# Two-layer graph network: edge and node attention, then adjacency convolution

A Trainium2 kernel in raw Bass, and a series of changes to it. Each change is traced through the code, then its result is given.

The kernel normalises 4096 rows of 512 features, projects them into `gT_hi`/`gT_lo` and `s_hi`/`s_lo`, and then steps over 32 tiles of 128 rows, each in 8 chunks of 512 columns. Scores are symmetric, so a tile in super-row R computes chunks from R upward and loads the lower ones from `scores_dram`, where transposed chunks of earlier super-rows were stored. In one step the tensor engine makes score products, transposes and attention products. The vector engine masks scores with `penalty`, takes maxima and multiplies probabilities by the adjacency, while the scalar engine evacuates PSUM and takes exponentials. The five instruction streams are ordered only by counting semaphores such as `score_done`, `masked`, `probs_made` and `raw_made`. A last phase multiplies the transposed adjacency by the stored `y` tiles and writes the output.

## The inputs

The reference program's inputs, by name, type and shape:

~~~text
x: float32 [4096, 512]
adj: float32 [4096, 4096]
L0_gnn_weight: float32 [512, 512]
L0_gnn_bias: float32 [512]
L0_gnn_node_w: float32 [512, 1]
L0_gnn_edge_w: float32 [512, 512]
L1_gnn_weight: float32 [512, 512]
~~~

## The kernel

This version passes the check below. Parts that the changes do not touch are left out, as marked.

~~~python
from contextlib import ExitStack
import concourse.bass as bass
from concourse import mybir
import numpy as np
P = 128
N, D = 4096, 512
TILES = N // P
KD = D // P
CW = 512
CHUNKS = N // CW
BPC = CW // P
GT = 4
GROUPS = TILES // GT
EPS = 1e-5
NEG_BIG = -9000000000000000.0
H_SCALE = 64.0
W_SCALE = 64.0
G_SCALE = 8.0
S_SCALE = 16.0
P_SCALE = 256.0
Y_SCALE = 64.0
E_SCALE = G_SCALE * G_SCALE
SUPER = CW // P
SUPERS = TILES // SUPER
class Row:
    def __init__(self, R, s, par):
        self.R, self.s, self.par = R, s, par
        self.tile = s * 2 + (SUPER * R + par)
        self.last = isinstance(s, int) and self.tile == TILES - 1
        computed, moved = CHUNKS - R, CHUNKS - 1 - R
        self.computed0 = s * (2 * computed) + (sum(SUPER * (CHUNKS - r) for r in range(R)) + par * computed)
        self.moved0 = s * (2 * moved) + (sum(SUPER * (CHUNKS - 1 - r) for r in range(R)) + par * moved)
        self.moved_half = s * moved + sum(SUPER // 2 * (CHUNKS - 1 - r) for r in range(R))
        self.loaded_half = s * R + sum(SUPER // 2 * r for r in range(R))
    def score_bank(self, c):
        return (self.par * (CHUNKS - self.R) + c - self.R) % 2
    def moved_slot(self, c):
        return (self.par * (CHUNKS - 1 - self.R) + c - self.R - 1) % 2
    def moved_uses(self, c):
        return self.moved_half + (self.par * (CHUNKS - 1 - self.R) + c - self.R - 1) // 2
    def loaded_slot(self, c):
        return (self.par * self.R + c) % 2
    def loaded_uses(self, c):
        return self.loaded_half + (self.par * self.R + c) // 2
def wait_from(engine, semaphore, value):
    if isinstance(value, int) and value <= 0:
        return
    engine.wait_ge(semaphore, value)
def build_program(nc, x, adj, weight, bias, node_w, edge_w, weight1, out):
    f32, f16 = mybir.dt.float32, mybir.dt.float16
    ALU, ACT, AX = mybir.AluOpType, mybir.ActivationFunctionType, mybir.AxisListType
    adjT_dram = nc.dram_tensor("adjT_scratch", (TILES, P, N), f16, kind="Internal").ap()
    y_dram = nc.dram_tensor("y_scratch", (TILES, P, 2, D), f16, kind="Internal").ap()
    scores_dram = nc.dram_tensor("scores_scratch", (TILES, P, N), f32, kind="Internal").ap()
    x1_dram = nc.dram_tensor("x1_scratch", (TILES, P, D), f32, kind="Internal").ap()
    x_groups = x.rearrange("(g t p) d -> g p t d", t=GT, p=P)
    x_tiles = x.rearrange("(t p) d -> t p d", p=P)
    adj_tiles = adj.rearrange("(t p) n -> t p n", p=P)
    out_tiles = out.rearrange("(t p) d -> t p d", p=P)
    with ExitStack() as ctx:
        def sb(name, shape, dt):
            return ctx.enter_context(nc.sbuf_tensor(name, shape, dt))
        def sem(name):
            return ctx.enter_context(nc.semaphore(name))
        gT_hi = sb("gT_hi", [P, KD, N], f16)
        gT_lo = sb("gT_lo", [P, KD, N], f16)
        s_hi = sb("s_hi", [P, TILES, D], f16)
        s_lo = sb("s_lo", [P, TILES, D], f16)
        probs = sb("probs", [P, N], f32)
        adj_sb = sb("adj_sb", [P, 2, N], f32)
        w1_hl = sb("w1_hl", [P, 2, KD, D], f16)
        shared = sb("shared", [P, 8192], f16)
        g_cur = sb("g_cur", [P, 2, KD, P], f16)
        x_sb = sb("x_sb", [P, D], f32)
        scoresT_sb = sb("scoresT_sb", [P, 2, BPC, P], f32)
        loaded = sb("loaded", [P, 2, CW], f32)
        h1_sb = sb("h1_sb", [P, D], f32)
        h1T = sb("h1T", [P, 2, KD, P], f16)
        y_out = sb("y_out", [P, 2, D], f16)
        bias_sb = sb("bias_sb", [P, D], f32)
        ident = sb("ident", [P, P], f32)
        ones = sb("ones", [P, P], f32)
        half = sb("half", [P, GT], f32)
        node_f = sb("node_f", [P, KD], f32)
        node_hl = sb("node_hl", [P, 2, KD], f16)
        logits = sb("logits", [P, TILES], f32)
        node_att = sb("node_att", [P, TILES], f32)
        node_col = sb("node_col", [P, 1], f32)
        node_neg = sb("node_neg", [P, 1], f32)
        node_sum = sb("node_sum", [P, 1], f32)
        node_rec = sb("node_rec", [P, 1], f32)
        node_row = sb("node_row", [P, P], f32)
        stats = sb("stats", [P, GT, 6], f32)
        moments = sb("moments", [P, GT, 2], f32)
        var_eps = sb("var_eps", [P, GT], f32)
        rough = sb("rough", [P, GT], f32)
        newton = sb("newton", [P, GT], f32)
        rstd = sb("rstd", [P, GT], f32)
        chunk_max = sb("chunk_max", [P, CHUNKS], f32)
        row_max = sb("row_max", [P, 1], f32)
        neg_max = sb("neg_max", [P, 1], f32)
        chunk_sum = sb("chunk_sum", [P, 2, CHUNKS], f32)
        row_sum = sb("row_sum", [P, 1], f32)
        row_rec = sb("row_rec", [P, 1], f32)
        row_fac = sb("row_fac", [P, 1], f32)
        edge_hl = shared[:, 0:4096].rearrange("p (h k n) -> p h k n", h=2, k=KD)
        w_hl = shared[:, 4096:8192].rearrange("p (h k n) -> p h k n", h=2, k=KD)
        hT = probs[:, :].bitcast(f16).rearrange("p (s h k n) -> p s h k n", s=2, h=2, k=KD)
        xg = adj_sb[:, 0, :].rearrange("p (s t d) -> p s t d", s=2, t=GT)
        hg = adj_sb[:, 1, :].rearrange("p (s t d) -> p s t d", s=2, t=GT)
        stage_edge = s_lo[:, 24:32, :].rearrange("p a b -> p (a b)").bitcast(f32)
        stage_w = s_hi[:, 24:32, :].rearrange("p a b -> p (a b)").bitcast(f32)
# ... lines 113 to 125 left out
        banks = ctx.enter_context(nc.psum_tensor("banks", [P, 8, 512], f32))
# ... lines 127 to 198 left out
        Y_LOADS = [(0, 16), (16, 28), (28, 31), (31, 32)]
# ... lines 200 to 207 left out
        def steps(engine, step, unroll_last=False):
            for par in range(2):
                step(par, Row(0, 0, par))
            for par in range(2):
                step(2 + par, Row(0, 1, par))
            for R in range(1, SUPERS):
                if unroll_last and R == SUPERS - 1:
                    for s in range(SUPER // 2):
                        for par in range(2):
                            row = Row(R, s, par)
                            step(row.tile, row)
                else:
                    with engine.Fori(0, SUPER // 2) as s:
                        for par in range(2):
                            row = Row(R, s, par)
                            step(row.tile, row)
        def parts(i, row):
            if isinstance(i, int):
                return row is not None, 1 <= i <= TILES, i >= 2
            return True, True, True
        @block.sync
        def _(sp):
            sp.dma_start(xg[:, 0], x_groups[0]).then_inc(xg_in[0], 16)
            sp.dma_start(stage_edge.rearrange("p (k n) -> p k n", k=KD),
                         edge_w.rearrange("(k p) n -> p k n", p=P)).then_inc(edge_in, 16)
            sp.dma_start(xg[:, 1], x_groups[1]).then_inc(xg_in[1], 16)
            sp.dma_start(stage_w.rearrange("p (k n) -> p k n", k=KD),
                         weight.rearrange("(k p) n -> p k n", p=P)).then_inc(weight_in, 16)
            with nc.allow_non_contiguous_dma(reason="512 words, once"):
                sp.dma_start(node_f[:, :], node_w.rearrange("(k p) o -> p (k o)", p=P)).then_inc(node_in, 16)
            sp.dma_start(stage_w1.rearrange("p (k n) -> p k n", k=KD),
                         weight1.rearrange("(k p) n -> p k n", p=P)).then_inc(w1_in, 16)
            sp.dma_start(bias_sb[:, :], bias.rearrange("(o n) -> o n", o=1).to_broadcast((P, D))).then_inc(bias_in, 16)
            with sp.Fori(0, (GROUPS - 2) // 2) as s:
                for half_ in range(2):
                    g = s * 2 + half_
                    sp.wait_ge(h_made, g * GT + GT)
                    sp.dma_start(xg[:, half_], x_groups[bass.ds(g + 2, 1)].rearrange("o p t d -> (o p) t d")
                                 ).then_inc(xg_in[half_], 16)
            def load_adj(i, slot):
                for hf in range(2):
                    sp.dma_start(adj_sb[:, slot, hf * 2048:(hf + 1) * 2048],
                                 adj_tiles[bass.ds(i, 1), :, hf * 2048:(hf + 1) * 2048].rearrange("o p n -> (o p) n")
                                 ).then_inc(adj_in[slot][hf], 16)
            def load_x(i):
                sp.dma_start(x_sb[:, :], x_tiles[bass.ds(i, 1)].rearrange("o p d -> (o p) d")).then_inc(x_in, 16)
            sp.wait_ge(h_made, TILES)
            load_adj(0, 0)
            load_x(0)
            def load_scores(row, c):
                i = row.tile
                sp.wait_ge(masked, i * CHUNKS + (c - 1 if c >= 2 else 0))
                sp.dma_start(loaded[:, row.loaded_slot(c), :],
                             scores_dram[bass.ds(i, 1), :, c * CW:(c + 1) * CW].rearrange("o p n -> (o p) n")
                             ).then_inc(loaded_in[row.loaded_slot(c)], 16)
            def store_scoresT(row, c):
                slot = row.moved_slot(c)
                sp.wait_ge(scoresT_made, row.moved0 + c - row.R)
                sp.dma_start(scores_dram[c * BPC:(c + 1) * BPC, :, bass.ds(row.tile * P, P)].rearrange("b p n -> p b n"),
                             scoresT_sb[:, slot]).then_inc(scoresT_out[slot], 16)
            def store_y(y):
                sp.wait_ge(y_lo_made, y + 1)
                sp.dma_start(y_dram[bass.ds(y, 1)].rearrange("o p h d -> (o p) h d"), y_out[:, :, :]).then_inc(y_stored, 16)
            def step(i, row=None):
                scores, products, layer1 = parts(i, row)
                R = row.R if row else 0
                if scores and R:
                    for sl in range(2):
                        sp.wait_ge(scoresT_out[sl], 16 * sum(SUPER // 2 * (CHUNKS - 1 - r) for r in range(R)))
                    for c in range(min(R, 2)):
                        load_scores(row, c)
                if layer1:
                    sp.wait_ge(x1_made, i - 1)
                    sp.dma_start(x1_dram[bass.ds(i - 2, 1)].rearrange("o p d -> (o p) d"), x_sb[:, :]).then_inc(x1_out, 16)
                if scores:
                    if isinstance(i, int) and i == 0:
                        sp.wait_ge(hT_done, GROUPS * KD)
                        load_adj(1, 1)
                    elif not row.last:
                        sp.wait_ge(probs_made, i * CHUNKS)
                        sp.wait_ge(adjT_done, i * CHUNKS)
                        load_adj(i + 1, 1 - row.par)
                if layer1 and products:
                    sp.wait_ge(x1_out, (i - 1) * 16)
                    sp.wait_ge(h1_made, i - 1)
                    load_x(i - 1)
                for c in range(2, CHUNKS):
                    if c == CHUNKS - 1 and layer1:
                        store_y(i - 2)
                    if scores and c < R:
                        load_scores(row, c)
                    if scores and c > R + 1:
                        store_scoresT(row, c - 1)
                if scores and R < CHUNKS - 1:
                    store_scoresT(row, CHUNKS - 1)
            steps(sp, step, unroll_last=True)
            def load_y(n):
                a, b = Y_LOADS[n]
                for hl, to in ((0, y_hi), (1, y_lo)):
                    sp.dma_start(to[:, a:b, :], y_dram[a:b, :, hl, :].rearrange("j p d -> p j d")).then_inc(y_in[n], 16)
            def load_adjT(G, slot):
                sp.dma_start(adjT_grp[slot], adjT_dram[bass.ds(G * GT, GT)].rearrange("t p n -> p t n")).then_inc(adjT_in[slot], 16)
            def load_x1(G, slot):
                sp.dma_start(x1_grp[:, slot], x1_dram[bass.ds(G * GT, GT)].rearrange("t p d -> p t d")).then_inc(x1_in[slot], 16)
            sp.wait_ge(score_done, SUPER * sum(CHUNKS - R for R in range(SUPERS)))
            sp.wait_ge(y_stored, 28 * 16)
            load_y(0)
            load_y(1)
            sp.wait_ge(probs_made, TILES * CHUNKS)
            for sl in range(2):
                sp.wait_ge(adjT_out[sl], TILES * 2 * 16)
            load_adjT(0, 0)
            step(TILES)
            sp.wait_ge(y_stored, 31 * 16)
            load_y(2)
            sp.wait_ge(pT_done, TILES * CHUNKS)
            sp.wait_ge(x1_out, 31 * 16)
            load_x1(0, 0)
            load_x1(1, 1)
# ... lines 327 to 330 left out
            load_y(3)
            sp.wait_ge(x1_out, TILES * 16)
            def group(G, slot, ahead):
                if ahead:
                    sp.wait_ge(z_done, G * GT + GT)
                    load_adjT(G + 2, slot)
                for t in range(GT):
                    sp.wait_ge(out_made, G * GT + t + 1)
                    sp.dma_start(out_tiles[bass.ds(G * GT + t, 1)].rearrange("o p d -> (o p) d"),
                                 out_grp[:, slot, t]).then_inc(out_stored[slot], 16)
                if ahead:
                    load_x1(G + 2, slot)
# ... lines 343 to 347 left out
            for sl in range(2):
                sp.wait_ge(out_stored[sl], GROUPS // 2 * GT * 16)
        @block.gpsimd
        def _(pool):
# ... lines 352 to 362 left out
            def copy_g(i):
                for hl, src in ((0, gT_hi), (1, gT_lo)):
                    nc.gpsimd.tensor_copy(g_cur[:, hl], src[:, :, bass.ds(i * P, P)]).then_inc(g_cur_made, 1)
            pool.wait_ge(g_lo_made, GROUPS * KD)
            pool.wait_ge(g_hi_made, GROUPS * KD)
            copy_g(0)
            def step(i, row=None):
                scores, products, layer1 = parts(i, row)
                par = row.par if row else 0
                if layer1:
                    pool.wait_ge(var_made, i - 1 + GROUPS)
                    nc.gpsimd.tensor_tensor(rough[:, 0:1], var_eps[:, 0:1], half[:, 0:1], ALU.pow).then_inc(rough_made, 1)
                if products:
                    pool.wait_ge(x_in, i * 16)
                    nc.gpsimd.tensor_tensor(x_sb[:, :], x_sb[:, :], bias_sb[:, :], ALU.add).then_inc(xb_made, 1)
                if scores and not row.last:
                    pool.wait_ge(score_done, row.computed0 + CHUNKS - row.R)
                    copy_g(i + 1)
            steps(pool, step, unroll_last=True)
# ... lines 382 to 384 left out
        def _(act):
            def hi_of_weight(to, src, arrived):
                act.wait_ge(arrived, 16)
                nc.scalar.activation(to, src, ACT.Copy, scale=W_SCALE).then_inc(w_hi_made, 1)
            hi_of_weight(edge_hl[:, 0].rearrange("p k n -> p (k n)"), stage_edge, edge_in)
            hi_of_weight(w_hl[:, 0].rearrange("p k n -> p (k n)"), stage_w, weight_in)
            hi_of_weight(node_hl[:, 0], node_f[:, :], node_in)
            def hT_hi(g, k, slot):
                act.wait_ge(hT_done, g * KD + k + 1)
                wait_from(act, node_done, g - 1)
                nc.scalar.activation(hT[:, slot, 0, k], hT_ps[k % 2], ACT.Relu).then_inc(hT_hi_made, 1)
            def project(g, slot, ahead):
                for m in range(KD):
                    if ahead:
                        hT_hi(g + 1, m, 1 - slot)
                    act.wait_ge(g_done, g * KD + m + 1)
                    nc.scalar.activation(gT_hi[:, m, bass.ds(g * CW, CW)], g_ps[m % 2], ACT.Copy,
                                         scale=G_SCALE / (H_SCALE * W_SCALE)).then_inc(g_hi_made, 1)
                for t in range(GT):
                    act.wait_ge(s_done, g * GT + t + 1)
                    nc.scalar.activation(s_hi[:, bass.ds(g * GT + t, 1)].rearrange("p o d -> p (o d)"), s_ps[t % 2],
                                         ACT.Copy, scale=S_SCALE / (H_SCALE * W_SCALE)).then_inc(s_hi_made, 1)
# ... lines 407 to 410 left out
            with act.Fori(0, (GROUPS - 2) // 2) as s:
                project(s * 2 + 1, 1, True)
                project(s * 2 + 2, 0, True)
            project(GROUPS - 1, 1, False)
            def copy_scoresT(row, c):
                act.wait_ge(scoresT_done, row.moved0 + c - row.R)
                slot = row.moved_slot(c)
                wait_from(act, scoresT_out[slot], row.moved_uses(c) * 16)
                nc.scalar.activation(scoresT_sb[:, slot].rearrange("p b n -> p (b n)"), scoresT_ps,
                                     ACT.Copy).then_inc(scoresT_made, 1)
            def store_adjT(i, pair):
                act.wait_ge(adjT_made, i * CHUNKS + 2 * pair + 2)
                act.dma_start(adjT_dram[bass.ds(i, 1), :, pair * 1024:(pair + 1) * 1024].rearrange("o p n -> (o p) n"),
                              adjT_sb[:, pair % 2, :]).then_inc(adjT_out[pair % 2], 16)
            def step(i, row=None):
                scores, products, layer1 = parts(i, row)
                par = row.par if row else 0
                first = isinstance(i, int) and i == 0
                for c in range(CHUNKS):
                    if scores and c in (2, 4, 6):
                        store_adjT(i, c // 2 - 1)
                    if products:
                        n = (i - 1) * CHUNKS + c
                        act.wait_ge(pT_done, n + 1)
                        wait_from(act, att_done, n - 1)
                        nc.scalar.activation(pT_hi[:, c % 2].rearrange("p b n -> p (b n)"), pT_ps[c % 2], ACT.Copy,
                                             scale=P_SCALE).then_inc(pT_hi_made, 1)
                    if scores and c > row.R:
                        act.wait_ge(masked, i * CHUNKS + c + 1)
                        wait_from(act, scoresT_done, row.moved0 + c - row.R - 2)
                        nc.scalar.activation(raw[:, row.moved_slot(c), :], score_ps[row.score_bank(c)],
                                             ACT.Copy).then_inc(raw_made, 1)
                    if scores:
                        act.wait_ge(adjT_done, i * CHUNKS + c + 1)
                        if c % 2 == 0:
                            wait_from(act, adjT_out[(c // 2) % 2], (i * 2 + c // 4) * 16)
                        nc.scalar.activation(adjT_sb[:, (c // 2) % 2, (c % 2) * CW:(c % 2 + 1) * CW], adjT_ps,
                                             ACT.Copy).then_inc(adjT_made, 1)
                    if scores and c > row.R + 1:
                        copy_scoresT(row, c - 1)
                    if layer1 and c == 3:
                        act.wait_ge(h1T_done, i - 1)
                        nc.scalar.activation(h1T[:, 0].rearrange("p k n -> p (k n)"), h1T_ps, ACT.Relu).then_inc(h1T_hi_made, 1)
                    if layer1 and c == 6:
                        act.wait_ge(y_done, i - 1)
                        wait_from(act, y_stored, (i - 2) * 16)
                        nc.scalar.activation(y_out[:, 0], y_ps, ACT.Copy,
                                             scale=Y_SCALE / (H_SCALE * W_SCALE)).then_inc(y_hi_made, 1)
                    if first and c == 4:
                        act.wait_ge(node_step, 3)
                        nc.scalar.activation(node_att[:, :], logits[:, :], ACT.Exp, bias=node_neg[:, :],
                                             accum_out=node_sum[:, :]).then_inc(node_exp_made, 1)
                if scores:
                    store_adjT(i, CHUNKS // 2 - 1)
                    act.wait_ge(max_step, i * 2 + 2)
                    for c in range(CHUNKS):
                        piece = probs[:, c * CW:(c + 1) * CW]
# ... lines 468 to 474 left out
            def group(G, slot):
                for t in range(GT):
                    act.wait_ge(z_done, G * GT + t + 1)
                    nc.scalar.activation(out_grp[:, slot, t], banks[:, slot * GT + t, :], ACT.Relu,
                                         scale=1.0 / Y_SCALE).then_inc(relu_made, 1)
            group(0, 0)
            group(1, 1)
            with act.Fori(1, GROUPS // 2) as s:
                for slot in range(2):
                    act.wait_ge(out_stored[slot], s * GT * 16)
                    group(s * 2 + slot, slot)
        @block.vector
        def _(dve):
            def lo_of(to, src, scale, hi, made):
                nc.vector.scalar_tensor_tensor(out=to, in0=src, scalar=scale, in1=hi,
                                               op0=ALU.mult, op1=ALU.subtract).then_inc(made, 1)
            def newton_step(n, width):
                nc.vector.tensor_tensor(newton[:, 0:width], rough[:, 0:width], rough[:, 0:width], ALU.mult).then_inc(stats_made, 1)
                dve.wait_ge(stats_made, n + 1)
                nc.vector.tensor_tensor(newton[:, 0:width], newton[:, 0:width], var_eps[:, 0:width], ALU.mult).then_inc(stats_made, 1)
                dve.wait_ge(stats_made, n + 2)
                nc.vector.tensor_scalar(newton[:, 0:width], newton[:, 0:width], -0.5 * H_SCALE, 1.5 * H_SCALE,
                                        ALU.mult, ALU.add).then_inc(stats_made, 1)
                dve.wait_ge(stats_made, n + 3)
                nc.vector.tensor_tensor(rstd[:, 0:width], newton[:, 0:width], rough[:, 0:width], ALU.mult).then_inc(stats_made, 1)
                dve.wait_ge(stats_made, n + 4)
            GROUP_STATS = GT + 1 + 4
            def gather_stats(g, slot):
                for t in range(GT):
                    nc.vector.bn_stats(stats[:, t, :], xg[:, slot, t]).then_inc(stats_made, 1)
            def normalise(g, slot):
                base = g * GROUP_STATS
                for t in range(GT):
                    last = nc.vector.bn_aggr(moments[:, t, :], stats[:, t, :])
                last.then_inc(stats_made, 1)
                dve.wait_ge(stats_made, base + GT + 1)
                nc.vector.tensor_scalar(var_eps[:, :], moments[:, :, 1], EPS, None, ALU.add).then_inc(var_made, 1)
                dve.wait_ge(rough_made, g + 1)
                newton_step(base + GT + 1, GT)
                for t in range(GT):
                    nc.vector.tensor_scalar(hg[:, slot, t], xg[:, slot, t], moments[:, t, 0:1], rstd[:, t:t + 1],
                                            ALU.subtract, ALU.mult).then_inc(h_made, 1)
            def hT_lo(g, k, slot):
                dve.wait_ge(hT_hi_made, g * KD + k + 1)
                nc.vector.scalar_tensor_tensor(out=hT[:, slot, 1, k], in0=hT_ps[k % 2], scalar=0.0, in1=hT[:, slot, 0, k],
                                               op0=ALU.max, op1=ALU.subtract).then_inc(hT_lo_made, 1)
            def project(g, slot, ahead, x_count):
# ... lines 522 to 527 left out
                if x_count is not None:
                    dve.wait_ge(xg_in[slot], x_count)
                    dve.wait_ge(hT_done, g * KD + KD)
                    gather_stats(g + 2, slot)
                for t in range(GT):
# ... lines 533 to 560 left out
            normalise(1, 1)
            dve.wait_ge(w_hi_made, 4)
            lo_of(w1_hl[:, 1].rearrange("p k n -> p (k n)"), stage_w1, W_SCALE,
                  w1_hl[:, 0].rearrange("p k n -> p (k n)"), w_lo_made)
            project(0, 0, True, 32)
            with dve.Fori(0, (GROUPS - 4) // 2) as s:
                project(s * 2 + 1, 1, True, s * 16 + 32)
                project(s * 2 + 2, 0, True, s * 16 + 48)
            project(GROUPS - 3, 1, True, GROUPS // 2 * 16)
            project(GROUPS - 2, 0, True, None)
            project(GROUPS - 1, 1, False, None)
            dve.wait_ge(logits_made, GROUPS)
            nc.vector.tensor_reduce(out=node_col[:, :], in_=logits[:, :], axis=AX.X, op=ALU.max).then_inc(node_step, 1)
            dve.wait_ge(node_step, 1)
            nc.vector.tensor_scalar(node_row[:, :], ones[:, :], node_col[:, :], None, ALU.mult).then_inc(node_step, 1)
            def make_penalty(i, c, par):
                if c % 4 == 0:
                    dve.wait_ge(adj_in[par][c // 4], (i - par) * 8 + 16)
                wait_from(dve, masked, i * CHUNKS + c - 1)
                nc.vector.tensor_scalar(penalty[:, c % 2], adj_sb[:, par, c * CW:(c + 1) * CW], 0.0,
                                        NEG_BIG * E_SCALE, ALU.is_le, ALU.mult).then_inc(penalty_made, 1)
            def wait_for_scores(i, row, c):
                if c < row.R:
                    dve.wait_ge(loaded_in[row.loaded_slot(c)], row.loaded_uses(c) * 16 + 16)
                    dve.wait_ge(pT_done, (i - 1) * CHUNKS + c + 1)
                else:
                    dve.wait_ge(score_done, row.computed0 + c - row.R + 1)
                dve.wait_ge(penalty_made, i * CHUNKS + c + 1)
            STATS0 = GROUPS * GROUP_STATS
            TILE_STATS = 2 + 4
            def step(i, row=None):
                scores, products, layer1 = parts(i, row)
                par = row.par if row else 0
                first = isinstance(i, int) and i == 0
                if scores:
                    make_penalty(i, 0, par)
                for c in range(CHUNKS):
                    if layer1 and c == 1:
                        dve.wait_ge(stats_made, STATS0 + (i - 2) * TILE_STATS + 1)
                    if scores and c == CHUNKS - 1:
                        wait_for_scores(i, row, c)
                    if products:
                        dve.wait_ge(pT_hi_made, (i - 1) * CHUNKS + c + 1)
                        lo_of(pT_lo[:, c % 2].rearrange("p b n -> p (b n)"), pT_ps[c % 2], P_SCALE,
                              pT_hi[:, c % 2].rearrange("p b n -> p (b n)"), pT_lo_made)
                    if layer1 and c == 1:
                        nc.vector.bn_aggr(moments[:, 0, :], stats[:, 0, :]).then_inc(stats_made, 1)
                    if scores and c < CHUNKS - 1:
                        wait_for_scores(i, row, c)
                        make_penalty(i, c + 1, par)
                    if scores:
                        source = loaded[:, row.loaded_slot(c), :] if c < row.R else score_ps[row.score_bank(c)]
                        nc.vector.tensor_tensor_reduce(probs[:, c * CW:(c + 1) * CW], source, penalty[:, c % 2],
                                                       1.0, -3.0e38, ALU.add, ALU.max,
                                                       chunk_max[:, c:c + 1]).then_inc(masked, 1)
                    if layer1 and c == 0:
                        dve.wait_ge(x1_made, i - 1)
                        nc.vector.bn_stats(stats[:, 0, :], x_sb[:, :]).then_inc(stats_made, 1)
                    if layer1 and c == 1:
                        base = STATS0 + (i - 2) * TILE_STATS
                        dve.wait_ge(stats_made, base + 2)
                        nc.vector.tensor_scalar(var_eps[:, 0:1], moments[:, 0, 1:2], EPS, None, ALU.add).then_inc(var_made, 1)
                        dve.wait_ge(rough_made, i - 1 + GROUPS)
                        newton_step(base + 2, 1)
                        wait_from(dve, h1T_done, i - 2)
                        nc.vector.tensor_scalar(h1_sb[:, :], x_sb[:, :], moments[:, 0, 0:1], rstd[:, 0:1],
                                                ALU.subtract, ALU.mult).then_inc(h1_made, 1)
                    if layer1 and c == 3:
                        dve.wait_ge(h1T_hi_made, i - 1)
# ... lines 630 to 645 left out
                if scores:
                    dve.wait_ge(masked, i * CHUNKS + CHUNKS)
                    nc.vector.tensor_reduce(out=row_max[:, :], in_=chunk_max[:, :], axis=AX.X, op=ALU.max).then_inc(max_step, 1)
                    dve.wait_ge(max_step, i * 2 + 1)
                    nc.vector.tensor_scalar(neg_max[:, :], row_max[:, :], -1.0 / E_SCALE, None, ALU.mult).then_inc(max_step, 1)
                    for c in range(CHUNKS):
                        piece = probs[:, c * CW:(c + 1) * CW]
                        dve.wait_ge(exp_made, i * CHUNKS + c + 1)
                        nc.vector.tensor_tensor(piece, piece, adj_sb[:, par, c * CW:(c + 1) * CW], ALU.mult).then_inc(probs_made, 1)
                if products:
                    base = (i - 1) * 3
# ... lines 657 to 661 left out
                    dve.wait_ge(sum_step, base + 2)
                    nc.vector.tensor_tensor(row_fac[:, :], row_rec[:, :], node_att[:, bass.ds(i - 1, 1)], ALU.mult).then_inc(sum_step, 1)
                    dve.wait_ge(sum_step, base + 3)
                    dve.wait_ge(xb_made, i)
# ... lines 666 to 679 left out
        def _(pe):
            def product(bank, stationary, moving, done):
                for k in range(KD):
                    for n, (a, b) in enumerate(((0, 0), (0, 1), (1, 0))):
                        last = nc.tensor.matmul(bank, stationary(a, k), moving(b, k), start=(k == 0 and n == 0),
                                                stop=(k == KD - 1 and n == 2))
                last.then_inc(done, 1)
            def transposed(bank, block_of, done):
                for b in range(BPC):
                    last = nc.tensor.transpose(bank[:, b * P:(b + 1) * P], block_of(b), ident[:, :])
                last.then_inc(done, 1)
            def transpose_h(g, k, slot):
                pe.wait_ge(h_made, g * GT + GT)
                wait_from(pe, hT_lo_made, g * KD + k - 1)
                transposed(hT_ps[k % 2], lambda t: hg[:, slot, t, k * P:(k + 1) * P], hT_done)
            def project(g, slot, ahead):
# ... lines 696 to 706 left out
                for t in range(GT):
# ... lines 708 to 710 left out
                    for k in range(KD):
                        for n, (a, b) in enumerate(((0, 0), (0, 1), (1, 0))):
                            last = nc.tensor.matmul(node_ps[:, t:t + 1], hT[:, slot, a, k, rows], node_hl[:, b, k:k + 1],
                                                    start=(k == 0 and n == 0), stop=(k == KD - 1 and n == 2))
                last.then_inc(node_done, 1)
            pe.wait_ge(ident_made, 2)
            for k in range(KD):
# ... lines 718 to 724 left out
            def transpose_scores(row, c):
                m = row.moved0 + c - row.R - 1
                pe.wait_ge(raw_made, m + 1)
                wait_from(pe, scoresT_made, m)
                transposed(scoresT_ps, lambda b: raw[:, row.moved_slot(c), b * P:(b + 1) * P], scoresT_done)
            def add_products(i, c):
                n = (i - 1) * CHUNKS + c
                pe.wait_ge(pT_lo_made, n + 1)
                if c == 0:
                    wait_from(pe, x1_made, i - 1)
                for b in range(BPC):
                    j = c * BPC + b
                    for m, (pT, s) in enumerate(((pT_hi, s_hi), (pT_hi, s_lo), (pT_lo, s_hi))):
                        last = nc.tensor.matmul(att_ps, pT[:, c % 2, b, :], s[:, j, :], start=(j == 0 and m == 0),
                                                stop=(j == TILES - 1 and m == 2))
                last.then_inc(att_done, 1)
            def step(i, row=None):
                scores, products, layer1 = parts(i, row)
                par = row.par if row else 0
                first = isinstance(i, int) and i == 0
                for c in range(CHUNKS):
                    if products:
                        n = (i - 1) * CHUNKS + c
                        pe.wait_ge(probs_made, n + 1)
                        wait_from(pe, pT_lo_made, n - 1)
                        transposed(pT_ps[c % 2], lambda b: probs[:, c * CW + b * P:c * CW + (b + 1) * P], pT_done)
                    if scores and c >= row.R:
                        k = c - row.R
                        if k == 0:
                            pe.wait_ge(g_cur_made, i * 2 + 2)
                        wait_from(pe, masked, i * CHUNKS + (c - 1 if k >= 2 else 0))
                        wait_from(pe, raw_made, row.moved0 + (k - 2 if k >= 2 else 0))
                        product(score_ps[row.score_bank(c)], lambda a, k: g_cur[:, a, k, :],
                                lambda b, k: (gT_hi, gT_lo)[b][:, k, c * CW:(c + 1) * CW], score_done)
                        if k >= 2:
                            transpose_scores(row, c - 1)
                    if scores:
                        if c % 4 == 0:
                            pe.wait_ge(adj_in[par][c // 4], (i - par) * 8 + 16)
                        wait_from(pe, adjT_made, i * CHUNKS + c)
                        transposed(adjT_ps, lambda b: adj_sb[:, par, c * CW + b * P:c * CW + (b + 1) * P], adjT_done)
                    if layer1 and c == 2:
                        pe.wait_ge(h1_made, i - 1)
                        wait_from(pe, y_lo_made, i - 2)
                        transposed(h1T_ps, lambda k: h1_sb[:, k * P:(k + 1) * P], h1T_done)
# ... lines 770 to 772 left out
                    if first and c == 0:
                        pe.wait_ge(node_step, 2)
                        nc.tensor.matmul(y_ps[:, 0:P], node_row[:, :], ident[:, :], start=True, stop=True).then_inc(node_row_done, 1)
                    if first and c == 5:
                        pe.wait_ge(node_exp_made, 1)
# ... lines 778 to 788 left out
            def group(G, slot, first=False):
                for j in range(TILES):
                    if first:
                        for n, (a, b) in enumerate(Y_LOADS):
                            if j == a:
                                pe.wait_ge(y_in[n], 32)
                    for t in range(GT):
                        for m, y in enumerate((y_hi, y_lo)):
                            last = nc.tensor.matmul(banks[:, slot * GT + t, :], adjT_grp[slot][:, t, j * P:(j + 1) * P],
                                                    y[:, j, :], start=(j == 0 and m == 0), stop=(j == TILES - 1 and m == 1))
                        if j == TILES - 1:
                            last.then_inc(z_done, 1)
            pe.wait_ge(adjT_in[0], 16)
            group(0, 0, first=True)
# ... lines 803 to 809 left out
_INS = ["x", "adj", "L0_gnn_weight", "L0_gnn_bias", "L0_gnn_node_w", "L0_gnn_edge_w", "L1_gnn_weight"]
def kernel(**inputs):
# ... lines 812 to 815 left out
    for name in _INS:
        a = np.ascontiguousarray(inputs[name])
        arrays[f"in_{name}"] = a
        args.append(nc.dram_tensor(f"in_{name}", a.shape, mybir.dt.from_np(a.dtype), kind="ExternalInput").ap())
    out = nc.dram_tensor("out", (N, D), mybir.dt.float32, kind="ExternalOutput").ap()
# ... lines 821 to 824 left out
~~~

## The check

Each version is built for the chip and then run in the instruction-level simulator with its race detector on. The run must end, and the outputs must be finite and agree with the reference within bounds. A version can fail by a data race (a PSUM bank conflict among them), a semaphore race, a deadlock, NaN or inf, wrong values, a read of memory that it has not written, or a refusal by the build. The simulator fills memory that was never written with NaN and refuses most reads of bytes that still belong to an earlier tile.

## Change 1, to the kernel above

~~~diff
--- before.py
+++ after.py
@@ -576,7 +576,6 @@
             def make_penalty(i, c, par):
                 if c % 4 == 0:
                     dve.wait_ge(adj_in[par][c // 4], (i - par) * 8 + 16)
-                wait_from(dve, masked, i * CHUNKS + c - 1)
                 nc.vector.tensor_scalar(penalty[:, c % 2], adj_sb[:, par, c * CW:(c + 1) * CW], 0.0,
                                         NEG_BIG * E_SCALE, ALU.is_le, ALU.mult).then_inc(penalty_made, 1)
             def wait_for_scores(i, row, c):
~~~

The change deletes the wait on `masked` in `make_penalty`, so the vector engine no longer waits on that semaphore before it writes `penalty[:, c % 2]`. Two things are to be checked: whether the `tensor_tensor_reduce` of chunk c - 2 has finished reading that `penalty` slot before the write reaches it, and whether `make_penalty(i, 0, par)` comes after the previous tile's last read of slot 0.

In `make_penalty`, chunk c writes slot `c % 2`, which the `tensor_tensor_reduce` of chunk c - 2 reads. That reduce raises `masked` to `i * CHUNKS + c - 1`, the value the deleted line asked for. Take tile 0, iteration 1. The vector queue has issued the penalties of chunks 0 and 1 and then the reduce of chunk 0, which reads slot 0. Next `wait_for_scores` asks for `score_done` 2 and `penalty_made` 2. The second penalty was issued before that reduce, and the tensor engine's product for chunk 1 waits for a `masked` of only 0, so neither count includes the reduce.

`make_penalty(0, 2, 0)` then writes slot 0. The Trainium skill's VectorE page lets only a held instruction wait for all earlier ones to finish; with every operand here starting at partition 0 this write is not held, so issue order does not end the read.

Across tiles slot 0 is safe: its last reader is chunk 6, and `dve.wait_ge(masked, i * CHUNKS + CHUNKS)` closes the previous step. Within a tile, the write to slot 0 races with the reduce of chunk 0.

Verdict: it fails with a data race.

Result: the version failed with a data race.

~~~text
RaceCondition: Single-core race (core 0)
WRITE(shared) without proper synchronization with prior op READ(shared) which is DVE instruction #249, but this WRITE is only synchronized with DVE instructions through #248.
Prior Instruction I-5645 : DVE TENSOR_TENSOR_REDUCE_ADD_MAX out=[dt.float32@probs_set:[[4096, 128], [1, 512]], dt.float32@chunk_max_set:[[8, 128], [1, 1]]] in=[dt.float32@banks_set:[[4096, 128], [1, 512]], dt.float32@shared_set:[[4096, 128], [1, 512]], -300000000000000000000000000000000000000, 1] isa_opcode=174 verify=True op_name=TENSOR_TENSOR_REDUCE_ADD_MAX rd1_en=True subdim=0 shape=CustomDveShape.TTSS imm2=0.0 row=1 perf_max=0 stateful=False 
[cut]
~~~

## Change 2, to the kernel above

~~~diff
--- before.py
+++ after.py
@@ -436,7 +436,7 @@
                         nc.scalar.activation(pT_hi[:, c % 2].rearrange("p b n -> p (b n)"), pT_ps[c % 2], ACT.Copy,
                                              scale=P_SCALE).then_inc(pT_hi_made, 1)
                     if scores and c > row.R:
-                        act.wait_ge(masked, i * CHUNKS + c + 1)
+                        act.wait_ge(score_done, row.computed0 + c - row.R + 1)
                         wait_from(act, scoresT_done, row.moved0 + c - row.R - 2)
                         nc.scalar.activation(raw[:, row.moved_slot(c), :], score_ps[row.score_bank(c)],
                                              ACT.Copy).then_inc(raw_made, 1)
@@ -576,7 +576,6 @@
             def make_penalty(i, c, par):
                 if c % 4 == 0:
                     dve.wait_ge(adj_in[par][c // 4], (i - par) * 8 + 16)
-                wait_from(dve, masked, i * CHUNKS + c - 1)
                 nc.vector.tensor_scalar(penalty[:, c % 2], adj_sb[:, par, c * CW:(c + 1) * CW], 0.0,
                                         NEG_BIG * E_SCALE, ALU.is_le, ALU.mult).then_inc(penalty_made, 1)
             def wait_for_scores(i, row, c):
~~~

The change makes the scalar engine's copy into `raw` wait on `score_done` instead of `masked`, and deletes the wait on `masked` in `make_penalty`. Two things are to be checked: whether the copy into `raw` and the `tensor_tensor_reduce` are kept from reading one `score_ps` bank at once, and whether each `penalty` slot is rewritten only after the `tensor_tensor_reduce` that reads it has finished.

For each chunk above `row.R`, `score_ps[row.score_bank(c)]` has two readers: the scalar engine's copy into `raw` and the vector engine's reduce. The copy now waits for `score_done` at `row.computed0 + c - row.R + 1`, and `wait_for_scores` asks for the same value, so one product releases both. In tile 0 this begins with chunk 1, in bank 1. Two engines reading one bank and quadrant at the same time collide, so this is one fault.

In iteration 1 of tile 0, `make_penalty(0, 2, 0)` writes `penalty` slot 0, which the reduce of chunk 0 reads. That reduce raises `masked` to 1, the count the deleted line required. What stands ahead of the write is `score_done` 2 and `penalty_made` 2. The second penalty was issued before the reduce, and the product for chunk 1 waits for a `masked` of 0, so neither covers the read.

The vector queue issues this write ahead of the reduce of chunk 1, the vector half of the first bank collision. The race on slot 0 is therefore met first.

Verdict: it fails with a data race.

Result: the version failed with a data race.

~~~text
RaceCondition: Single-core race (core 0)
WRITE(shared) without proper synchronization with prior op READ(shared) which is DVE instruction #249, but this WRITE is only synchronized with DVE instructions through #248.
Prior Instruction I-5741 : DVE TENSOR_TENSOR_REDUCE_ADD_MAX out=[dt.float32@probs_set:[[4096, 128], [1, 512]], dt.float32@chunk_max_set:[[8, 128], [1, 1]]] in=[dt.float32@banks_set:[[4096, 128], [1, 512]], dt.float32@shared_set:[[4096, 128], [1, 512]], -300000000000000000000000000000000000000, 1] isa_opcode=174 verify=True op_name=TENSOR_TENSOR_REDUCE_ADD_MAX rd1_en=True subdim=0 shape=CustomDveShape.TTSS imm2=0.0 row=1 perf_max=0 stateful=False 
[cut]
~~~

## Change 3, to the kernel above

~~~diff
--- before.py
+++ after.py
@@ -244,15 +244,15 @@
                     sp.wait_ge(h_made, g * GT + GT)
                     sp.dma_start(xg[:, half_], x_groups[bass.ds(g + 2, 1)].rearrange("o p t d -> (o p) t d")
                                  ).then_inc(xg_in[half_], 16)
-            def load_adj(i, slot):
-                for hf in range(2):
-                    sp.dma_start(adj_sb[:, slot, hf * 2048:(hf + 1) * 2048],
-                                 adj_tiles[bass.ds(i, 1), :, hf * 2048:(hf + 1) * 2048].rearrange("o p n -> (o p) n")
-                                 ).then_inc(adj_in[slot][hf], 16)
+            def load_adj(i, slot, hf):
+                cols = slice(hf * N // 2, (hf + 1) * N // 2)
+                sp.dma_start(adj_sb[:, slot, cols], adj_tiles[bass.ds(i, 1), :, cols].rearrange("o p n -> (o p) n")
+                             ).then_inc(adj_in[slot][hf], 16)
             def load_x(i):
                 sp.dma_start(x_sb[:, :], x_tiles[bass.ds(i, 1)].rearrange("o p d -> (o p) d")).then_inc(x_in, 16)
             sp.wait_ge(h_made, TILES)
-            load_adj(0, 0)
+            load_adj(0, 0, 0)
+            load_adj(0, 0, 1)
             load_x(0)
             def load_scores(row, c):
                 i = row.tile
@@ -279,27 +279,26 @@
                 if layer1:
                     sp.wait_ge(x1_made, i - 1)
                     sp.dma_start(x1_dram[bass.ds(i - 2, 1)].rearrange("o p d -> (o p) d"), x_sb[:, :]).then_inc(x1_out, 16)
-                if scores:
-                    if isinstance(i, int) and i == 0:
-                        sp.wait_ge(hT_done, GROUPS * KD)
-                        load_adj(1, 1)
-                    elif not row.last:
-                        sp.wait_ge(probs_made, i * CHUNKS)
-                        sp.wait_ge(adjT_done, i * CHUNKS)
-                        load_adj(i + 1, 1 - row.par)
-                if layer1 and products:
-                    sp.wait_ge(x1_out, (i - 1) * 16)
-                    sp.wait_ge(h1_made, i - 1)
-                    load_x(i - 1)
+                if scores and not products:
+                    sp.wait_ge(hT_done, GROUPS * KD)
+                    load_adj(1, 1, 0)
+                    load_adj(1, 1, 1)
                 for c in range(2, CHUNKS):
-                    if c == CHUNKS - 1 and layer1:
-                        store_y(i - 2)
+                    if scores and products and not row.last and c in (4, 7):
+                        sp.wait_ge(probs_made, i * CHUNKS - (4 if c == 4 else 0))
+                        load_adj(i + 1, 1 - row.par, 0 if c == 4 else 1)
                     if scores and c < R:
                         load_scores(row, c)
                     if scores and c > R + 1:
                         store_scoresT(row, c - 1)
+                    if layer1 and products and c == 5:
+                        sp.wait_ge(x1_out, (i - 1) * 16)
+                        sp.wait_ge(h1_made, i - 1)
+                        load_x(i - 1)
                 if scores and R < CHUNKS - 1:
                     store_scoresT(row, CHUNKS - 1)
+                if layer1:
+                    store_y(i - 2)
             steps(sp, step, unroll_last=True)
             def load_y(n):
                 a, b = Y_LOADS[n]
~~~

The change splits `load_adj` into halves issued at chunks 4 and 7, drops its wait on `adjT_done`, and moves `load_x` and `store_y` later in the sync engine's step. Two things are to be checked: whether all reads of each `adj_sb` half, the tensor engine's transposes included, finish before `load_adj` overwrites it, and whether every wait ahead of `load_x` and `store_y` can be met without them.

In iteration 4 of step i, chunks 0 to 3 of slot `1 - row.par`, last used by tile i - 1, are overwritten once `probs_made` reaches `i * CHUNKS - 4`, that tile's fourth multiply; iteration 7 asks for its eighth. Every multiply follows `dve.wait_ge(masked, i * CHUNKS + CHUNKS)`, hence all eight reduces and the penalties they waited for. It also follows `exp_made`, and the scalar engine reaches its loop over `piece` only after eight `adjT_done` waits. Penalties, multiplies and transposes have therefore all read the half.

Ahead of `load_x(i - 1)` stand `probs_made` at `i * CHUNKS - 4`, `x1_made` and `h1_made` at i - 1, the sync engine's own earlier stores, `masked` up to `i * CHUNKS + 4`, and `scoresT_made` up to chunk 4. That load feeds `xb_made` i, awaited by the vector engine after all eight chunks of step i. It also precedes `copy_g(i + 1)`, while tile i uses the copy made in step i - 1.

`store_y(i - 2)` raises `y_stored` to (i - 1) * 16. The scalar engine in step i asks for `(i - 2) * 16`, supplied by the store ending step i - 1. No circle forms.

Verdict: it passes the check.

Result: the version passed the check.

## Change 4, to the kernel above

~~~diff
--- before.py
+++ after.py
@@ -20,6 +20,7 @@
 P_SCALE = 256.0
 Y_SCALE = 64.0
 E_SCALE = G_SCALE * G_SCALE
+AHEAD = 2
 SUPER = CW // P
 SUPERS = TILES // SUPER
 class Row:
@@ -79,6 +80,7 @@
         y_out = sb("y_out", [P, 2, D], f16)
         bias_sb = sb("bias_sb", [P, D], f32)
         ident = sb("ident", [P, P], f32)
+        ident_16 = sb("ident_16", [P, P], f16)
         ones = sb("ones", [P, P], f32)
         half = sb("half", [P, GT], f32)
         node_f = sb("node_f", [P, KD], f32)
@@ -89,7 +91,7 @@
         node_neg = sb("node_neg", [P, 1], f32)
         node_sum = sb("node_sum", [P, 1], f32)
         node_rec = sb("node_rec", [P, 1], f32)
-        node_row = sb("node_row", [P, P], f32)
+        node_row = loaded[:, 0, 0:P]
         stats = sb("stats", [P, GT, 6], f32)
         moments = sb("moments", [P, GT, 2], f32)
         var_eps = sb("var_eps", [P, GT], f32)
~~~

The change adds the constant `AHEAD` and the buffer `ident_16`, and makes `node_row` a view of slot 0 of `loaded` instead of its own buffer. Two things are to be checked: whether the SBUF tensors, `ident_16` included, fit in a partition, and whether every use of `node_row` is finished before the first `load_scores` writes slot 0 of `loaded`.

`ident_16` is `[P, P]` in f16, which is 128 * 2 = 256 bytes per partition. `node_row` was `[P, P]` in f32, 512 bytes, and now occupies the first 128 of the 512 words in slot 0 of `loaded`. A partition thus holds 256 bytes less than in the kernel that already builds, and `AHEAD` is a Python integer that takes no memory.

The vector engine writes `node_row` before its first step and raises `node_step` to 2. The tensor engine waits for that 2 in tile 0, chunk 0, and reads `node_row` in the matmul into `y_ps[:, 0:P]`. `load_scores` is called only for chunks below `row.R`, so first for tile 4 with R = 1, where `loaded_slot(0)` is 0.

That load waits for `masked` 32, eight reduces for each of tiles 0 to 3. Tile 0's reduce of chunk 1 needed `score_done` 2, from a product issued after the `node_row` matmul. The Trainium skill's TensorE page says matmuls complete in program order, so the write and the read of `node_row` are both over before the load is issued.

Verdict: it passes the check.

Result: the version passed the check.

## Change 5, to the kernel above

~~~diff
--- before.py
+++ after.py
@@ -436,7 +436,7 @@
                         nc.scalar.activation(pT_hi[:, c % 2].rearrange("p b n -> p (b n)"), pT_ps[c % 2], ACT.Copy,
                                              scale=P_SCALE).then_inc(pT_hi_made, 1)
                     if scores and c > row.R:
-                        act.wait_ge(masked, i * CHUNKS + c + 1)
+                        act.wait_ge(score_done, row.computed0 + c - row.R + 1)
                         wait_from(act, scoresT_done, row.moved0 + c - row.R - 2)
                         nc.scalar.activation(raw[:, row.moved_slot(c), :], score_ps[row.score_bank(c)],
                                              ACT.Copy).then_inc(raw_made, 1)
~~~

The change makes the scalar engine's copy from `score_ps` into `raw` wait for the chunk's `score_done` count instead of its `masked` count. Two things are to be checked: whether the tensor engine rewrites a `score_ps` bank only after both that copy and the `tensor_tensor_reduce` have read it, and whether those two reads are kept from accessing one bank at once.

Chunk c computes into bank `row.score_bank(c)`, last used in the tile by chunk c - 2. With k = c - R at least 2, the tensor engine waits for `masked` at `i * CHUNKS + c - 1`, which covers the reduces through chunk c - 2, and for `raw_made` at `row.moved0 + k - 2`, which covers the copies through chunk c - 2. For k below 2 the two counts are those of all earlier tiles. A bank is rewritten only after both reads.

Now the two reads themselves. The copy into `raw` waits for `score_done` at `row.computed0 + c - row.R + 1`. The reduce passes `wait_for_scores`, which asks for the same count. In tile 0, chunk 1, both need `score_done` 2 and both read bank 1 over all partitions; the copy's other wait, on `scoresT_done`, has the value -1 and is skipped. The replaced `masked` count was what put the copy behind the reduce.

The Trainium skill's PSUM page says two engines on one bank and quadrant collide, read against read included, and colliding reads can return wrong data. Scalar and vector engine meet unordered on bank 1.

Verdict: it fails with a data race.

Result: the version failed with a data race.

~~~text
PsumBankConflict: PSUM bank conflict (core 0): DVE READ(banks) and the earlier Activation READ(banks) both use PSUM bank 1, partitions 0-31, and nothing orders them: the earlier instruction is Activation instruction #102 and engine DVE is only synchronized with Activation instructions through #100. Two engines may not access one 2048-byte PSUM bank within the same 32-partition quadrant at the same time, reads included and whether or not their bytes overlap (here partitions 0-127 on Activation and 0-127 on DVE): the bank is one single-ported RAM per partition and the hardware does not arbitrate. On trn2 the NEFF runs to completion and NRT reports TRAINIUM_NC_ERROR_TYPE_PSUM_COLLISION (NRT_EXEC_COMPLETED_WITH_ERR, code 1004), a colliding read can return corrupted data and a colliding Activation or DVE write is mostly dropped; measured for every pairing of a PE write, an Activation read or write and a DVE read or write in one block, clean across quadrants and across banks. Order the two with a semaphore wait, or put them on different banks. (neuron-cc's scheduler fences such pairs, in a pass concourse does not run; Tile serializes the accesses to each PSUM bank.)
[cut]
~~~
